# Gated cross-attention, then a block-quantised gated feed-forward, both with residuals

A Trainium2 kernel in raw Bass, and a series of changes to it. Each change is traced through the code, then its result is given.

The kernel handles 2 × 1024 rows as 16 tiles of 128 rows. Each engine runs its own instruction stream over iterations -1 to 21, of which 7 to 12 form a `Fori` loop of three trips; different stages of several tiles are in flight in one iteration. The PE computes scores, attention values, gate and up projections, transposes and the down projection into eight PSUM banks (`psS`, `psG`, `psT`, `psO`, two each), while the scalar, vector and GpSimd engines do softmax, normalisation, activation and rounding to blocks of 16. Query, key and gate/up operands are split into a rounded part and a remainder. Counting semaphores order the engines: each stage adds a fixed number per tile, and `done` and `free` wait for the total that a given tile implies.

## The inputs

The reference program's inputs, by name, type and shape:

~~~text
x: float32 [2, 1024, 256]
ctx_1024: float32 [2, 77, 256]
g_xattn: float32 [1]
g_ffn: float32 [1]
L0_xattn_Wq: float32 [256, 256]
L0_xattn_bq: float32 [256]
L0_xattn_Wk: float32 [256, 256]
L0_xattn_bk: float32 [256]
L0_xattn_Wv: float32 [256, 256]
L0_xattn_bv: float32 [256]
L0_xattn_Wo: float32 [256, 256]
L0_xattn_bo: float32 [256]
L0_ffn_w_gate: float32 [704, 256]
L0_ffn_w_up: float32 [704, 256]
L0_ffn_w_down: float32 [256, 704]
~~~

## The kernel

This version passes the check below. Parts that the changes do not touch are left out, as marked.

~~~python
from contextlib import ExitStack
import numpy as np
import concourse.bass as bass
from concourse import mybir
F32 = mybir.dt.float32
F32R = mybir.dt.float32r
BF16 = mybir.dt.bfloat16
ALU = mybir.AluOpType
ACT = mybir.ActivationFunctionType
AX = mybir.AxisListType
P = 128
B, L, D = 2, 1024, 256
S = 77
NH, HD = 16, 16
I = 704
BLK = 16
KC = D // P
TILES = B * L // P
HPC = P // HD
GH = 4
NG = NH // GH
GW = GH * S
SC = (NH * S + P - 1) // P
SLOTS = 3
VW = HD + 1
JW = 256
JS = [min(JW, I - j * JW) for j in range((I + JW - 1) // JW)]
NJ = len(JS)
HC = (I + P - 1) // P
XB, HB = D // BLK, I // BLK
EPS = 1e-5
C0 = 1.5 * 2.0 ** 22
BELOW_1 = 1.0 - 2.0 ** -24
XQ_AT = 7
LAG = 2
FIRST_LOOP, TRIPS = 5 + LAG, 3
def head_base(c):
    return min(c * P // S, NH - SLOTS)
def constants():
    ident = np.eye(P, dtype=np.float32)
    row = np.arange(P)
    kmask = (row[:, None] // HD == np.arange(HPC)[None, :]).astype(np.float32)
    vmask = np.zeros((P, SC, SLOTS, VW), np.float32)
    for c in range(SC):
        r = c * P + row
        for j in range(SLOTS):
            vmask[:, c, j, :] = ((r // S == head_base(c) + j) & (r < NH * S))[:, None]
    return ident, kmask, vmask.reshape(P, SC * SLOTS * VW)
def build(nc, x, ctx, g_x, g_f, Wq, bq, Wk, bk, Wv, bv, Wo, bo, Wg, Wu, Wd, ident_c, kmask_c, vmask_c, out):
    with ExitStack() as st:
        def sb(name, shape, dt=F32):
            return st.enter_context(nc.sbuf_tensor(name, shape, dt))
        def sem(name):
            return st.enter_context(nc.semaphore(name))
        X = sb("X", [P, TILES * D])
        ident = sb("ident", [P, P])
        kmask = sb("kmask", [P, HPC])
        vblk = sb("vblk", [P, B, SC, SLOTS * VW])
        wq = sb("wq", [P, KC, D])
        wk = sb("wk", [P, KC, D])
        wv = sb("wv", [P, KC, D])
        wo = sb("wo", [P, KC, D])
        bqc = sb("bqc", [P, KC])
        bkc = sb("bkc", [P, KC])
        bvr = sb("bvr", [1, D])
        ones = sb("ones", [1, P])
        bo_b = sb("bo_b", [P, D])
        gbo = sb("gbo", [P, D])
# ... lines 69 to 80 left out
        kTl = sb("kTl", [P, KC, B * S])
        kh = sb("kh", [P, B, KC, HPC * S], F32R)
        kl = sb("kl", [P, B, KC, HPC * S], F32R)
        wgh = sb("wgh", [P, KC, 2 * I], F32R)
        wgl = sb("wgl", [P, KC, 2 * I], F32R)
        wdT = sb("wdT", [P, HC, D])
        PIECES = [("gu", 0, 4), ("gu", 4, 4), ("gu", 8, 3), ("dn", 0, 1), ("dn", 1, 1)]
        GU_PIECES = 3
        WMAX = 4 * D
# ... lines 90 to 117 left out
        xa = sb("xa", [P, D])
        xc = sb("xc", [P, D], BF16)
        xneg = sb("xneg", [P, D])
        xq = sb("xq", [P, 2, D])
        xqh = sb("xqh", [P, 2, KC, P], F32R)
        xql = sb("xql", [P, 2, KC, P], F32R)
        th = sb("th", [P, 2, JW])
        tg1 = sb("tg1", [P, 2, JW])
        h = sb("h", [P, 2, I])
        heat = sb("heat", [P, 4 * P], BF16)
        hm = sb("hm", [P, HB])
        hs = sb("hs", [P, 2, HB])
        hr = sb("hr", [P, 2, HB])
        ha = sb("ha", [P, 2, I])
        hc = sb("hc", [P, 2, I], BF16)
        hq = sb("hq", [P, 2, HC * P])
        hT = sb("hT", [P, 2, HC * P])
        psS = [st.enter_context(nc.psum_tensor(f"psS{b}", [P, 512], F32)) for b in range(2)]
        psG = [st.enter_context(nc.psum_tensor(f"psG{b}", [P, 512], F32)) for b in range(2)]
        psT = [st.enter_context(nc.psum_tensor(f"psT{b}", [P, 512], F32)) for b in range(2)]
        psO = [st.enter_context(nc.psum_tensor(f"psO{b}", [P, 512], F32)) for b in range(2)]
        X_PAIRS = [0, 1, 2, 4, TILES // 2]
        l_x = [sem(f"l_x{k}") for k in range(len(X_PAIRS) - 1)]
        l_first = sem("l_first")
        (l_ctx, l_ident, l_wk, l_wq, l_wv, l_wo, l_vmask, l_bk, l_gates, l_bq, l_kmask, l_bv, l_bo, l_gate, l_up,
         l_down) = [sem(n) for n in ("l_ctx", "l_ident", "l_wk", "l_wq", "l_wv", "l_wo", "l_vmask", "l_bk", "l_gates",
                                     "l_bq", "l_kmask", "l_bv", "l_bo", "l_gate", "l_up", "l_down")]
        (s_fill, s_const, s_rows, s_cT, s_cTs, s_kT, s_kTs, s_ksp, s_kl, s_v, s_vs, s_vr, s_vb, s_tg,
         s_gbo) = [sem(n) for n in ("s_fill", "s_const", "s_rows", "s_cT", "s_cTs", "s_kT", "s_kTs", "s_ksp",
                                    "s_kl", "s_v", "s_vs", "s_vr", "s_vb", "s_tg", "s_gbo")]
        s_heat = sem("s_heat")
        s_kh = [sem(f"s_kh{b}") for b in range(B)]
        (w_max, w_scale, w_inv, w_a, w_c, w_t, w_r, w_q, w_T, w_hi, w_lo, w_dT, w_ds) = [
            sem(n) for n in ("w_max", "w_scale", "w_inv", "w_a", "w_c", "w_t", "w_r", "w_q", "w_T", "w_hi",
                             "w_lo", "w_dT", "w_ds")]
        (q_st, q_mv, q_ve, q_rstd, q_xn, q_xg, q_xnT, q_xnTs, q_q, q_hi, q_lo) = [
            sem(n) for n in ("q_st", "q_mv", "q_ve", "q_rstd", "q_xn", "q_xg", "q_xnT", "q_xnTs", "q_q", "q_hi", "q_lo")]
        s_sc, s_mx, s_ex, s_px = sem("s_sc"), sem("s_mx"), sem("s_ex"), sem("s_px")
        (b_pT, b_pTs, b_pv, b_rc, b_at, b_atT, b_atTs, b_wo, b_x1, b_st, b_mv, b_ve, b_rstd, b_xn, b_max,
         b_scale, b_inv, b_a, b_c, b_t, b_r, b_q) = [
            sem(n) for n in ("b_pT", "b_pTs", "b_pv", "b_rc", "b_at", "b_atT", "b_atTs", "b_wo", "b_x1",
                             "b_st", "b_mv", "b_ve", "b_rstd", "b_xn", "b_max", "b_scale", "b_inv", "b_a", "b_c",
                             "b_t", "b_r", "b_q")]
        LAST = TILES - 1
        PARTS = [(j * JW, j * JW + w, range(j * JW // P, (j * JW + w + P - 1) // P)) for j, w in enumerate(JS)]
        z_step = [sem(f"z_step{k}") for k in range(len(PARTS))]
        z_c, z_q, z_hT, z_hTs = [sem(n) for n in ("z_c", "z_q", "z_hT", "z_hTs")]
        c_xT, c_hi, c_lo, c_gu, c_th, c_t1, c_h = [sem(n) for n in ("c_xT", "c_hi", "c_lo", "c_gu", "c_th", "c_t1", "c_h")]
        (d_max, d_scale, d_inv, d_hr, d_a, d_c, d_cb, d_t, d_r, d_q, d_hT, d_hTs, d_dn, d_out, d_st) = [
            sem(n) for n in ("d_max", "d_scale", "d_inv", "d_hr", "d_a", "d_c", "d_cb", "d_t", "d_r", "d_q", "d_hT", "d_hTs",
                             "d_dn", "d_out", "d_st")]
        def live(n):
            return not isinstance(n, int) or 0 <= n < TILES
        def done(eng, s, per, n, k=None):
            if not isinstance(n, int) or n >= 0:
                eng.wait_ge(s, per * n + (per if k is None else k))
        def done_apart(eng, s, per, n, col):
            done(eng, s, per, n)
            eng.memset(scratch[:, col:col + 1], 0.0)
        def free(eng, *readers):
            for s, per, n, k in readers:
                if live(n):
                    return done(eng, s, per, n, k)
        def just(i, k):
            return isinstance(i, int) and i == k
        def Xt(n):
            return X[:, n * D:(n + 1) * D] if isinstance(n, int) else X[:, bass.ds(n * D, D)]
        def blocks(ap):
            return ap.rearrange("p (b k) -> p b k", k=BLK)
        def per_block(ap, nb):
            return ap.unsqueeze(2).to_broadcast([P, nb, BLK])
        def run(eng, iteration):
            for i in range(-1, FIRST_LOOP):
                iteration(i, i % 2)
            with eng.Fori(0, TRIPS) as t:
                iteration(2 * t + FIRST_LOOP, FIRST_LOOP % 2)
                iteration(2 * t + FIRST_LOOP + 1, (FIRST_LOOP + 1) % 2)
            for i in range(FIRST_LOOP + 2 * TRIPS, TILES + 4 + LAG):
                iteration(i, i % 2)
        Z_BANKS = (psT[0], psT[1], psS[1])
        def hidden_banks(n):
            return (psS[1], psS[0]) if just(n, LAST - 2) or just(n, LAST - 1) else (psT[1], psT[0])
# ... lines 200 to 204 left out
        W_BANKS = [(k, lo, min(lo + 4 * P, 2 * I)) for lo in range(0, 2 * I, 4 * P) for k in range(KC)]
# ... lines 206 to 212 left out
        NC = I // P
        R = I - NC * P
# ... lines 215 to 217 left out
        def _(sp):
            sp.dma_start(ctxs[:, :, :], ctx.rearrange("b s d -> s b d")).then_inc(l_ctx, 16)
            sp.dma_start(ident[:, :], ident_c).then_inc(l_ident, 16)
            xv = x.rearrange("b (t p) d -> p t b d", p=P)
            Xv = X[:, :].rearrange("p (t b d) -> p t b d", b=B, d=D)
            def load_x(k):
                a, e = X_PAIRS[k:k + 2]
                for b in range(B):
                    sp.dma_start(Xv[:, a:e, b], xv[:, a:e, b]).then_inc(l_first if (k, b) == (0, 0) else l_x[k], 16)
            sp.dma_start(wk[:, :, :], Wk.rearrange("(k p) n -> p k n", p=P)).then_inc(l_wk, 16)
            load_x(0)
            sp.dma_start(wq[:, :, :], Wq.rearrange("(k p) n -> p k n", p=P)).then_inc(l_wq, 16)
            sp.dma_start(wv[:, :, :], Wv.rearrange("(k p) n -> p k n", p=P)).then_inc(l_wv, 16)
            sp.dma_start(bvr[:, :], bv.rearrange("(a d) -> a d", a=1)).then_inc(l_bv, 16)
            sp.dma_start(gv[0:R, NC], Wg[NC * P:I, :]).then_inc(l_up, 16)
            sp.dma_start(gv[R:P, NC], Wu[0:P - R, :]).then_inc(l_up, 16)
            sp.dma_start(gv[:, NC + 1:], Wu[P - R:I, :].rearrange("(c p) d -> p c d", p=P)).then_inc(l_up, 16)
            load_x(1)
            for b in range(B):
                sp.dma_start(vblk[:, b].rearrange("p c v -> p (c v)"), vmask_c).then_inc(l_vmask, 16)
            sp.dma_start(wo[:, :, :], Wo.rearrange("(k p) n -> p k n", p=P)).then_inc(l_wo, 16)
            sp.dma_start(wraw[:, 2 * I * D // P:].rearrange("p (m h) -> p m h", m=KC),
                         Wd.rearrange("(m p) h -> p m h", p=P)).then_inc(l_down, 16)
            for k in range(2, len(l_x)):
                load_x(k)
            ov = out.rearrange("b (t p) d -> p t b d", p=P)
            def iteration(i, par):
                n, b = i - 4 - LAG, par
                if live(n):
                    done(sp, d_out, 1, n)
                    if isinstance(n, int):
                        dst = ov[:, n // 2, b, :]
                    else:
                        dst = ov[:, bass.ds(n // 2, 1), b, :].rearrange("p t d -> p (t d)")
                    sp.dma_start(dst, Xt(n)).then_inc(d_st, 16)
            run(sp, iteration)
            sp.wait_ge(d_st, 16 * TILES)
        @block.scalar
        def _(act):
            act.dma_start(bkc[:, :], bk.rearrange("(k p) -> p k", p=P), allow_slow_non_contiguous=True).then_inc(l_bk, 16)
            act.dma_start(kmask[:, :], kmask_c).then_inc(l_kmask, 16)
            act.dma_start(bqc[:, :], bq.rearrange("(k p) -> p k", p=P), allow_slow_non_contiguous=True).then_inc(l_bq, 16)
            act.dma_start(gates[:, 0:1], g_x.rearrange("(a d) -> a d", a=1).to_broadcast([P, 1])).then_inc(l_gates, 16)
            act.dma_start(gates[:, 1:2], g_f.rearrange("(a d) -> a d", a=1).to_broadcast([P, 1])).then_inc(l_gates, 16)
            act.dma_start(gv[:, 0:NC], Wg[0:NC * P, :].rearrange("(c p) d -> p c d", p=P)).then_inc(l_gate, 16)
            act.dma_start(bo_b[:, :], bo.rearrange("(a d) -> a d", a=1).to_broadcast([P, D])).then_inc(l_bo, 16)
            def gate_tanh():
                act.wait_ge(l_gates, 32)
                act.activation(tg[:, :], gates[:, :], ACT.Tanh).then_inc(s_tg, 1)
            def values_out(b):
                act.wait_ge(s_v, B)
                act.activation(vs[:, b], psO[1][0:S, b * D:(b + 1) * D], ACT.Copy).then_inc(s_vs, 1)
# ... lines 270 to 296 left out
            def exps(n, p, g):
# ... lines 298 to 300 left out
                for k in range(GH):
# ... lines 302 to 304 left out
                    if hd == 8 * P // S:
                        ins.then_inc(s_px, 1)
                ins.then_inc(s_ex, 1)
            def xn_out(n, p):
                done(act, q_xnT, 1, n)
                done(act, q_q, 1, n - 2)
                act.activation(xnT[:, p], psT[1][:, 0:KC * P], ACT.Copy).then_inc(q_xnTs, 1)
# ... lines 312 to 326 left out
            def att_out(n, p):
                done(act, b_atT, 1, n)
                done(act, b_wo, 1, n - 2)
                act.activation(attT[:, p], psT[1][:, 0:KC * P], ACT.Copy).then_inc(b_atTs, 1)
            def x_hi(n, p):
                done(act, c_xT, 1, n)
                done(act, c_gu, NJ, n - 2)
                act.activation(xqh[:, p].rearrange("p k t -> p (k t)"), psT[0][:, 0:KC * P], ACT.Copy).then_inc(c_hi, 1)
            def h_magic(n, p):
                done(act, d_a, 1, n)
                done(act, d_r, 1, n - 2)
                act.activation(hc[:, p], ha[:, p], ACT.Abs, scale=2.0 ** 22).then_inc(d_c, 1)
# ... lines 339 to 345 left out
            def last_out(k, p):
                act.wait_ge(z_hT, k + 1)
                a, m = PARTS[k][2][0] * P, len(PARTS[k][2]) * P
                act.activation(hT[:, p, a:a + m], Z_BANKS[k][:, 0:m], ACT.Copy).then_inc(z_hTs, 1)
            def last_magic(k, p):
                lo, hi, _ = PARTS[k]
                act.wait_ge(z_step[k], 4)
                act.activation(hc[:, p, lo:hi], ha[:, p, lo:hi], ACT.Abs, scale=2.0 ** 22).then_inc(z_c, 1)
            def x_magic(n):
                done(act, b_a, 1, n)
                done(act, b_r, 1, n - 1)
                act.activation(xc[:, :], xa[:, :], ACT.Abs, scale=2.0 ** 22).then_inc(b_c, 1)
            def tanh(n, p, j):
                done(act, c_gu, NJ, n, j + 1)
                act.activation(th[:, (p + j) % 2, 0:JS[j]], psG[(p + j) % 2][:, 0:JS[j]], ACT.Tanh,
                               scale=0.5).then_inc(c_th, 1)
# ... lines 362 to 434 left out
        def _(dve):
# ... lines 436 to 453 left out
            def keys_rounded():
                dve.wait_ge(s_kTs, KC)
                dve.tensor_copy(kTh[:, :, :], kT[:, :, :]).then_inc(s_ksp, 1)
            def keys_rest():
                dve.wait_ge(s_ksp, 1)
                dve.tensor_tensor(kTl[:, :, :], kT[:, :, :], kTh[:, :, :].bitcast(F32), ALU.subtract).then_inc(s_ksp, 1)
# ... lines 460 to 467 left out
            def values_mask(b):
# ... lines 469 to 471 left out
                dve.tensor_tensor(v4, psG[b][:, 0:SC * SLOTS * HD].rearrange("p (c h v) -> p c h v", h=SLOTS, v=HD),
                                  v4, ALU.mult).then_inc(s_vb, 1)
            def weights_scale(k):
                at, w, nb = wpiece(k)
# ... lines 476 to 482 left out
                dve.tensor_reduce(m, blocks(wraw[:, at:at + w]), AX.X, ALU.max,
                                  apply_absolute_value=True).then_inc(w_max, 1)
                dve.wait_ge(w_max, k + 1)
                if k >= 2:
# ... lines 487 to 491 left out
                if k >= 2:
                    dve.wait_ge(w_a, k - 1)
                dve.tensor_scalar(r, m, BELOW_1, None, ALU.mult).then_inc(w_inv, 1)
            def weights_add(k):
                at, w, nb = wpiece(k)
# ... lines 497 to 504 left out
            def weights_lo(t):
                k, lo, hi = W_BANKS[t]
                dve.wait_ge(w_hi, t + 1)
                for r0, r1, to in w_parts(lo, hi):
                    ins = dve.tensor_tensor(wgl[:, k, to:to + r1 - r0], psG[t % 2][:, r0 - lo:r1 - lo],
                                            wgh[:, k, to:to + r1 - r0].bitcast(F32), ALU.subtract)
                ins.then_inc(w_lo, 1)
            def norm_q_stats(n, p):
                if just(n, 0):
# ... lines 514 to 520 left out
            def norm_q_mean(n, p):
                done_apart(dve, q_st, 1, n, p)
                dve.bn_aggr(mv1[:, p], st1[:, p]).then_inc(q_mv, 1)
# ... lines 524 to 528 left out
            def maxima(n, p, g):
                done(dve, s_sc, NG, n, g + 1)
                dve.tensor_reduce(negmax[:, p, g * GH:(g + 1) * GH],
                                  psS[g % 2][:, 0:GW].rearrange("p (h s) -> p h s", s=S), AX.X, ALU.max,
                                  negate=True).then_inc(s_mx, 1)
            def gated(n, p, j):
                k, w = (p + j) % 2, JS[j]
# ... lines 536 to 545 left out
            def h_max(n, p, j):
                done(dve, c_h, NJ, n, j + 1)
                a, w = j * JW, JS[j]
                dve.tensor_reduce(hm[:, a // BLK:(a + w) // BLK], blocks(h[:, p, a:a + w]), AX.X, ALU.max,
                                  apply_absolute_value=True).then_inc(d_max, 1)
            def h_scale(n, p):
                done(dve, d_max, NJ, n)
# ... lines 553 to 558 left out
            def h_floor(n, p):
                done(dve, d_c, 1, n)
                dve.tensor_scalar(hc[:, p], hc[:, p], C0, None, ALU.max).then_inc(d_cb, 1)
            def h_add(n, p):
                done(dve, d_cb, 1, n)
                dve.tensor_tensor(ha[:, p], hc[:, p], ha[:, p], ALU.add).then_inc(d_t, 1)
# ... lines 565 to 568 left out
            def last_scale(k, p):
# ... lines 570 to 574 left out
                done(dve, d_scale, 1, LAST - 1)
                dve.tensor_reduce(m, blocks(hv), AX.X, ALU.max, apply_absolute_value=True).then_inc(z_step[k], 1)
                dve.wait_ge(z_step[k], 1)
                dve.tensor_scalar(sc, m, 1.0 / 6.0, 1e-12, ALU.mult, ALU.max).then_inc(z_step[k], 1)
# ... lines 579 to 583 left out
            def last_round(k, p):
                lo, hi, _ = PARTS[k]
                a, c = ha[:, p, lo:hi], hc[:, p, lo:hi]
                dve.wait_ge(z_c, k + 1)
                dve.scalar_tensor_tensor(out=a, in0=c, scalar=C0, in1=a, op0=ALU.max, op1=ALU.add).then_inc(z_step[k], 1)
                dve.wait_ge(z_step[k], 5)
                dve.scalar_tensor_tensor(out=a, in0=c, scalar=C0, in1=a, op0=ALU.max,
                                         op1=ALU.subtract).then_inc(z_step[k], 1)
                dve.wait_ge(z_step[k], 6)
                done(dve, d_hT, 2, LAST - 2)
                dve.tensor_tensor(blocks(hq[:, p, lo:hi]), blocks(a), per_block(hs[:, p, lo // BLK:hi // BLK], (hi - lo) // BLK),
                                  ALU.mult).then_inc(z_q, 1)
            def q_rest(n, p):
                if just(n, 0):
                    dve.wait_ge(l_bq, 16)
                done(dve, q_hi, KC, n)
                for k in range(KC):
                    dve.scalar_tensor_tensor(out=ql[:, p, k], in0=psO[0][:, k * P:(k + 1) * P],
                                             scalar=bqc[:, k:k + 1], in1=qh[:, p, k].bitcast(F32), op0=ALU.add,
                                             op1=ALU.subtract).then_inc(q_lo, 1)
            def gate_bias():
                dve.wait_ge(s_tg, 1)
                dve.wait_ge(l_bo, 16)
                dve.tensor_scalar(gbo[:, :], bo_b[:, :], tg[:, 0:1], None, ALU.mult).then_inc(s_gbo, 1)
            def x_lo(n, p):
                done(dve, c_hi, 1, n)
# ... lines 610 to 612 left out
            def att_norm(n, p):
                o = psO[1][:, 0:NH * VW].rearrange("p (h v) -> p h v", v=VW)
                done(dve, b_pv, 1, n)
                dve.reciprocal(rsum[:, p], o[:, :, HD]).then_inc(b_rc, 1)
                done(dve, b_rc, 1, n)
                done(dve, b_atT, 1, n - 2)
                dve.tensor_tensor(att[:, p].rearrange("p (h v) -> p h v", v=HD), o[:, :, 0:HD],
                                  rsum[:, p].unsqueeze(2).to_broadcast([P, NH, HD]), ALU.mult).then_inc(b_at, 1)
            def x1_sum(n, p):
                done(dve, b_wo, 1, n)
                done(dve, q_xg, 1, n)
                dve.scalar_tensor_tensor(out=Xt(n), in0=psO[0][:, 0:D], scalar=tg[:, 0:1], in1=Xt(n), op0=ALU.mult,
                                         op1=ALU.add).then_inc(b_x1, 1)
            def x1_stats(n, p):
                done_apart(dve, b_x1, 1, n, 2 + p)
                dve.bn_stats(st2[:, p], Xt(n)).then_inc(b_st, 1)
            def x1_mean(n, p):
                done_apart(dve, b_st, 1, n, 4 + p)
                dve.bn_aggr(mv2[:, p], st2[:, p]).then_inc(b_mv, 1)
            def x1_norm(n, p):
                done(dve, b_rstd, 1, n)
                if isinstance(n, int):
                    done(dve, b_a, 1, n - 1)
                dve.tensor_scalar(xn2[:, :], Xt(n), mv2[:, p, 0:1], rstd2[:, p:p + 1], ALU.subtract,
                                  ALU.mult).then_inc(b_xn, 1)
            def x_max(n):
                done(dve, b_xn, 1, n)
                dve.tensor_reduce(xm[:, :], blocks(xn2[:, :]), AX.X, ALU.max,
                                  apply_absolute_value=True).then_inc(b_max, 1)
            def x_scale(n):
                done(dve, b_max, 1, n)
                if isinstance(n, int):
                    done(dve, b_q, 1, n - 1)
                dve.tensor_scalar(xs[:, :], xm[:, :], 1.0 / 6.0, 1e-12, ALU.mult, ALU.max).then_inc(b_scale, 1)
            def x_inv(n):
                done(dve, b_scale, 1, n)
                dve.reciprocal(xr[:, :], xs[:, :]).then_inc(b_inv, 1)
            def x_a(n):
                done(dve, b_inv, 1, n)
                dve.scalar_tensor_tensor(out=blocks(xa[:, :]), in0=blocks(xn2[:, :]), scalar=BELOW_1,
                                         in1=per_block(xr[:, :], XB), op0=ALU.mult, op1=ALU.mult).then_inc(b_a, 1)
            def x_add(n):
                done(dve, b_c, 1, n)
# ... lines 656 to 661 left out
            def x_quant(n, p):
                done(dve, b_r, 1, n)
                done(dve, c_xT, 1, n - 2)
                dve.tensor_tensor(blocks(xq[:, p]), blocks(xneg[:, :]), per_block(xs[:, :], XB),
                                  ALU.mult).then_inc(b_q, 1)
            def iteration(i, par):
                pq, ps, pb, pc, pd = [(par + k) % 2 for k in (1, 0, 1, 0, 1)]
# ... lines 669 to 786 left out
            keys_bias()
            keys_rounded()
            norm_q_apply(0, 0)
            keys_rest()
            keys(0)
            weights_scale(0)
            run(dve, iteration)
        @block.gpsimd
        def _(pool):
            pool.memset(heat[:, :], 0.0).then_inc(s_heat, 1)
            pool.memset(mhalf[:, :], -0.5).then_inc(s_const, 1)
            pool.memset(eps[:, :], EPS).then_inc(s_const, 1)
            pool.memset(below1[:, :], BELOW_1).then_inc(s_const, 1)
            pool.wait_ge(s_const, 3)
            def rstd(s_in, s_ve, s_out, s_used, mv, ve, out_, n, p):
                done(pool, s_in, 1, n)
                pool.tensor_tensor(ve[:, p:p + 1], mv[:, p, 1:2], eps[:, :], ALU.add).then_inc(s_ve, 1)
                done(pool, s_ve, 1, n)
                done(pool, s_used, 1, n - 2)
                pool.tensor_tensor(out_[:, p:p + 1], ve[:, p:p + 1], mhalf[:, :], ALU.pow).then_inc(s_out, 1)
            def keys_lo(b):
                pool.wait_ge(s_ksp, 2)
                pool.wait_ge(l_kmask, 16)
                for k in range(KC):
                    ins = pool.tensor_tensor(kl[:, b, k].rearrange("p (h s) -> p h s", s=S),
                                             kTl[:, k, b * S:(b + 1) * S].unsqueeze(1).to_broadcast([P, HPC, S]),
                                             kmask[:, :].unsqueeze(2).to_broadcast([P, HPC, S]), ALU.mult)
                ins.then_inc(s_kl, 1)
            def weights_a(k):
# ... lines 816 to 826 left out
            def h_quant(n, p):
                done(pool, d_t, 1, n)
                pool.tensor_tensor(ha[:, p], hc[:, p], ha[:, p], ALU.subtract).then_inc(d_r, 1)
                done(pool, d_r, 1, n)
                done(pool, d_hT, 2, n - 2)
                pool.tensor_tensor(blocks(hq[:, p, 0:I]), blocks(ha[:, p]), per_block(hs[:, p], HB),
                                   ALU.mult).then_inc(d_q, 1)
# ... lines 834 to 876 left out
        def _(pe):
            def context_T():
                pe.wait_ge(l_ctx, 16)
                pe.wait_ge(l_ident, 16)
                for k in range(KC):
                    for b in range(B):
                        at = (k * B + b) * S
                        ins = pe.transpose(psT[0][:, at:at + S], ctxs[:, b, k * P:(k + 1) * P], ident[0:S, 0:S])
                ins.then_inc(s_cT, 1)
            def spin(o):
                for _ in range(2):
                    pe.matmul(o[:, :], heat[:, 0:P], heat[:, :], start=True, stop=True)
            def spin_start():
                pe.wait_ge(s_heat, 1)
                spin(psS[0])
            def spin_scores(n, g):
                free(pe, *(((s_ex, NG, n, g - 1),) if g >= 2 else ((s_ex, NG, n - 1, g + 3),)))
                spin(psS[g % 2])
            def spin_weights(t):
                if t < B:
                    pe.wait_ge(s_vb, t + 1)
                if t >= 2:
                    pe.wait_ge(w_lo, t - 1)
                spin(psG[t % 2])
            def keys_proj():
                pe.wait_ge(s_cTs, 1)
                pe.wait_ge(l_wk, 16)
                for m in range(KC):
                    for k in range(KC):
                        ins = pe.matmul(psT[1][:, m * B * S:(m + 1) * B * S], wk[:, k, m * P:(m + 1) * P],
                                        ctxT[:, k].rearrange("p b s -> p (b s)"), start=(k == 0), stop=(k == KC - 1))
                ins.then_inc(s_kT, 1)
            def values_in(b):
                if b == 0:
                    pe.wait_ge(l_wv, 16)
                    pe.wait_ge(l_bv, 16)
                    pe.wait_ge(s_fill, 4)
                o = psO[1][0:S, b * D:(b + 1) * D]
                for k in range(KC):
                    pe.matmul(o, ctxT[:, k, b], wv[:, k, :], start=(k == 0), stop=False)
                pe.matmul(o, ones[:, 0:S], bvr[:, :], start=False, stop=True).then_inc(s_v, 1)
            def values_rows(b):
                if b == 0:
                    pe.wait_ge(s_rows, 1)
                    pe.wait_ge(s_vs, B)
                for c in range(SC):
                    hb, r = head_base(c) * HD, c * P % S
                    ins = pe.matmul(psG[b][:, c * SLOTS * HD:(c + 1) * SLOTS * HD], rows[:, r:r + P],
                                    vs[:, b, hb:hb + SLOTS * HD], start=True, stop=True)
                ins.then_inc(s_vr, 1)
            def weights_T(t):
                k, lo, hi = W_BANKS[t]
                pe.wait_ge(w_q, lo // (4 * P) + 1)
                if t < B:
                    pe.wait_ge(s_vb, t + 1)
                if t >= 2:
                    pe.wait_ge(w_lo, t - 1)
                for r in range(lo, hi, P):
                    at = r // P * D + k * P
                    ins = pe.transpose(psG[t % 2][:, r - lo:r - lo + P], wraw[:, at:at + P], ident[:, :])
                ins.then_inc(w_T, 1)
            def weights_dT(t):
                pe.wait_ge(w_q, len(PIECES))
                if t < 2:
                    pe.wait_ge(w_lo, len(W_BANKS) - 1 + t)
                else:
                    pe.wait_ge(w_ds, t - 1)
                for c in range(2 * t, 2 * t + 2):
# ... lines 945 to 950 left out
            def scores(n, p, g):
                k, at = g // 2, (g % 2) * GW
                if g % 2 == 0:
                    done(pe, q_hi, KC, n, k + 1)
                if g == 0 and just(n, p):
                    pe.wait_ge(s_kh[p], 1)
                if g >= 2:
                    done(pe, s_ex, NG, n, g - 1)
                else:
                    done(pe, s_ex, NG, n - 1, g + 3)
                o, hi, lo = psS[g % 2][:, 0:GW], kh[:, p, k, at:at + GW], kl[:, p, k, at:at + GW]
                pe.matmul(o, qh[:, p, k], hi, start=True, stop=False)
                if g % 2 == 0:
                    done(pe, q_lo, KC, n, k + 1)
                pe.matmul(o, ql[:, p, k], hi, start=False, stop=False)
                if g == 0 and just(n, p):
                    pe.wait_ge(s_kl, p + 1)
                pe.matmul(o, qh[:, p, k], lo, start=False, stop=True).then_inc(s_sc, 1)
            def gate_up(n, p, j):
                if j == 0:
# ... lines 971 to 995 left out
            DOWN = [*range(4, HC), *range(4)]
            def down(p, c, first, last):
                return pe.matmul(psO[1][:, 0:D], hT[:, p, c * P:(c + 1) * P], wdT[:, c, :], start=(c == first),
                                 stop=(c == last))
# ... lines 1000 to 1003 left out
            def xn_T(n, p):
                done(pe, q_xn, 1, n)
                if just(n, 0):
                    pe.wait_ge(s_kTs, KC)
                free(pe, (d_hTs, 2, n - 5 - LAG, 1), (b_atTs, 1, n - 3, 1), (q_xnTs, 1, n - 1, 1))
                turn(psT[1], xn[:, p], KC).then_inc(q_xnT, 1)
# ... lines 1010 to 1019 left out
            def probs_T(n, p, part):
                if part == 1:
                    done(pe, s_px, 1, n)
                else:
                    done(pe, s_ex, NG, n, (2, 0, NG)[part])
                if part == 0:
                    free(pe, (c_lo, 1, n - 2 - LAG, 1), (b_pTs, 3, n - 1, 2))
                    turn(psT[0], probs[:, p], 4).then_inc(b_pT, 1)
                elif part == 1:
                    free(pe, (d_hTs, 2, n - 3 - LAG, 2), (b_pTs, 3, n, 1))
                    turn(psT[0], probs[:, p, 4 * P:8 * P], 4).then_inc(b_pT, 1)
                else:
                    free(pe, (q_xnTs, 1, n + 2, 1), (d_hTs, 2, n - 3 - LAG, 1))
                    turn(psT[1], probs[:, p, 8 * P:], 2).then_inc(b_pT, 1)
            def values_a(n, p):
                free(pe, (d_out, 1, n - 3 - LAG, 1), (b_at, 1, n - 1, 1))
                values(n, p, 0, XQ_AT)
            def values_b(n, p):
                values(n, p, XQ_AT, SC).then_inc(b_pv, 1)
# ... lines 1039 to 1042 left out
            def attention_out(n, p):
                if just(n, 0):
                    pe.wait_ge(l_wo, 16)
                done(pe, b_atTs, 1, n)
                free(pe, (q_lo, KC, n + 2, KC), (b_x1, 1, n - 1, 1))
                for k in range(KC):
                    ins = pe.matmul(psO[0][:, 0:D], attT[:, p, k * P:(k + 1) * P], wo[:, k, :], start=(k == 0),
                                    stop=(k == KC - 1))
                ins.then_inc(b_wo, 1)
            def x_T(n, p):
                done(pe, b_q, 1, n)
                if just(n, LAST):
                    done(pe, c_lo, 1, n - 1)
                else:
                    free(pe, (b_pTs, 3, n + 1 + LAG, 2), (d_hTs, 2, n - 2, 2))
                turn(psT[0], xq[:, p], KC).then_inc(c_xT, 1)
            def hidden_T(n, p, part):
                bank = hidden_banks(n)[part]
                done(pe, d_q, 1, n)
                if just(n, LAST - 2):
                    done(pe, s_ex, NG, LAST)
                elif just(n, LAST - 1):
                    done(pe, d_hTs, 2, n - 1, part + 1)
                elif part == 0:
                    free(pe, (b_atTs, 1, n + 2 + LAG, 1), (d_hTs, 2, n - 1, 1))
                else:
                    free(pe, (b_pTs, 3, n + 3 + LAG, 1), (c_lo, 1, n + 1, 1), (d_hTs, 2, n - 1, 2))
                a, m = [(4, 2), (0, 4)][part]
                turn(bank, hq[:, p, a * P:(a + m) * P], m).then_inc(d_hT, 1)
            def down_all(n, p):
                free(pe, (b_at, 1, n + 2 + LAG, 1), (d_out, 1, n - 1, 1))
                for c in DOWN:
                    if c == DOWN[0]:
# ... lines 1076 to 1080 left out
            def last_T(k, p):
                if k == 0:
                    done(pe, c_lo, 1, LAST)
                elif k == 1:
                    done(pe, b_atTs, 1, LAST)
                else:
                    done(pe, d_hTs, 2, LAST - 1, 1)
                pe.wait_ge(z_q, k + 1)
                chunks = PARTS[k][2]
                turn(Z_BANKS[k], hq[:, p, chunks[0] * P:], len(chunks)).then_inc(z_hT, 1)
            def last_down(k, p):
                if k == 0:
                    done(pe, d_out, 1, LAST - 1)
                pe.wait_ge(z_hTs, k + 1)
                for c in PARTS[k][2]:
                    ins = down(p, c, 0, HC - 1)
                if k == len(PARTS) - 1:
                    ins.then_inc(d_dn, 1)
            def iteration(i, par):
                pq, ps, pb, pc, pd = [(par + k) % 2 for k in (1, 0, 1, 0, 1)]
                if live(i + 1):
                    xn_T(i + 1, pq)
                if live(i - 1):
                    probs_T(i - 1, pb, 1)
                if just(i, 0):
                    spin_scores(0, 0)
                    spin_scores(0, 0)
                if just(i, 1):
                    spin_scores(1, 0)
                    spin_scores(1, 0)
                if just(i, 2):
                    spin_scores(2, 0)
                    spin_scores(2, 0)
                if just(i, 3):
                    spin_scores(3, 0)
                    spin_scores(3, 0)
                if just(i, 4):
                    spin_scores(4, 0)
                    spin_scores(4, 0)
                if live(i):
                    scores(i, ps, 0)
                if just(i, 0):
                    spin_scores(0, 1)
                    spin_scores(0, 1)
                if just(i, 1):
                    spin_scores(1, 1)
                    spin_scores(1, 1)
                if just(i, 2):
                    spin_scores(2, 1)
                    spin_scores(2, 1)
                if just(i, 3):
                    spin_scores(3, 1)
                    spin_scores(3, 1)
                if just(i, 4):
                    spin_scores(4, 1)
                    spin_scores(4, 1)
                if live(i):
                    scores(i, ps, 1)
                if live(i - 1):
                    probs_T(i - 1, pb, 2)
                if live(i + 1):
                    q_proj(i + 1, pq)
                if just(i, -1):
                    values_in(0)
                    values_in(1)
                if just(i, 0):
                    values_rows(0)
                if just(i, 1):
                    spin_weights(2)
                    spin_weights(2)
                    spin_weights(3)
                    spin_weights(3)
                if just(i, 1):
                    weights_T(2)
                    weights_T(3)
                if live(i - 1):
                    values_a(i - 1, pb)
                if just(i, 2):
                    weights_dT(0)
                    weights_dT(1)
                    weights_dT(2)
                if live(i - 2 - LAG):
                    x_T(i - 2 - LAG, pc)
                if live(i - 1):
                    values_b(i - 1, pb)
                if just(i, 0):
                    spin_scores(0, 2)
                    spin_scores(0, 2)
                if just(i, 1):
                    spin_scores(1, 2)
                    spin_scores(1, 2)
                if just(i, 2):
                    spin_scores(2, 2)
                    spin_scores(2, 2)
                if just(i, 3):
                    spin_scores(3, 2)
                    spin_scores(3, 2)
                if just(i, 4):
                    spin_scores(4, 2)
                    spin_scores(4, 2)
                if live(i):
                    scores(i, ps, 2)
                if live(i - 2 - LAG):
                    gate_up(i - 2 - LAG, pc, 0)
                if just(i, 0):
                    values_rows(1)
                if live(i - 1):
                    att_T(i - 1, pb)
                if live(i - 2 - LAG):
                    gate_up(i - 2 - LAG, pc, 1)
                if live(i - 1):
                    attention_out(i - 1, pb)
                if just(i, 1):
                    spin_weights(4)
                    spin_weights(4)
                    spin_weights(5)
                    spin_weights(5)
                if just(i, 1):
                    weights_T(4)
                    weights_T(5)
                if just(i, 0):
                    spin_scores(0, 3)
                    spin_scores(0, 3)
                if just(i, 1):
                    spin_scores(1, 3)
                    spin_scores(1, 3)
                if just(i, 2):
                    spin_scores(2, 3)
                    spin_scores(2, 3)
                if just(i, 3):
                    spin_scores(3, 3)
                    spin_scores(3, 3)
                if just(i, 4):
                    spin_scores(4, 3)
                    spin_scores(4, 3)
                if live(i):
                    scores(i, ps, 3)
                if live(i):
                    probs_T(i, ps, 0)
                if just(i, 0):
                    spin_weights(0)
                    spin_weights(0)
                    spin_weights(1)
                    spin_weights(1)
                if just(i, 0):
                    weights_T(0)
                    weights_T(1)
                if live(i - 3 - LAG) and not just(i - 3 - LAG, LAST):
                    hidden_T(i - 3 - LAG, pd, 0)
                if live(i - 2 - LAG):
                    gate_up(i - 2 - LAG, pc, 2)
                if live(i - 3 - LAG) and not just(i - 3 - LAG, LAST):
                    hidden_T(i - 3 - LAG, pd, 1)
                if live(i - 3 - LAG) and not just(i - 3 - LAG, LAST):
                    down_all(i - 3 - LAG, pd)
                if just(i - 3 - LAG, LAST):
                    last_T(0, pd)
                    last_down(0, pd)
                    last_T(1, pd)
                    last_down(1, pd)
                    last_T(2, pd)
                    last_down(2, pd)
            spin_start()
            spin_start()
            spin_start()
            spin_start()
            spin_start()
            spin_start()
            spin_start()
            spin_start()
            context_T()
            spin_start()
            spin_start()
            spin_start()
            keys_proj()
            spin_start()
            spin_start()
            spin_start()
            spin_start()
            spin_start()
            spin_start()
            spin_start()
            spin_start()
            spin_start()
            run(pe, iteration)
_INS = ["x", "ctx_1024", "g_xattn", "g_ffn", "L0_xattn_Wq", "L0_xattn_bq", "L0_xattn_Wk", "L0_xattn_bk",
        "L0_xattn_Wv", "L0_xattn_bv", "L0_xattn_Wo", "L0_xattn_bo", "L0_ffn_w_gate", "L0_ffn_w_up", "L0_ffn_w_down"]
def kernel(**inputs):
    import concourse.bacc as bacc
    from concourse.bass_utils import run_bass_kernel_spmd
    nc = bacc.Bacc("TRN2", target_bir_lowering=False, num_devices=1)
    arrays, args = {}, []
    given = [(n, np.ascontiguousarray(inputs[n])) for n in _INS]
    given += list(zip(("ident", "kmask", "vmask"), constants()))
    for name, a in given:
        arrays[f"in_{name}"] = a
        args.append(nc.dram_tensor(f"in_{name}", a.shape, mybir.dt.from_np(a.dtype), kind="ExternalInput").ap())
    args.append(nc.dram_tensor("out_x", (B, L, D), F32, kind="ExternalOutput").ap())
# ... lines 1279 to 1281 left out
~~~

## The check

Each version is built for the chip and then run in the instruction-level simulator with its race detector on. The run must end, and the outputs must be finite and agree with the reference within bounds. A version can fail by a data race (a PSUM bank conflict among them), a semaphore race, a deadlock, NaN or inf, wrong values, a read of memory that it has not written, or a refusal by the build. The simulator fills memory that was never written with NaN and refuses most reads of bytes that still belong to an earlier tile.

## Change 1, to the kernel above

~~~diff
--- before.py
+++ after.py
@@ -1146,11 +1146,6 @@
                 if just(i, 0):
                     values_rows(0)
                 if just(i, 1):
-                    spin_weights(2)
-                    spin_weights(2)
-                    spin_weights(3)
-                    spin_weights(3)
-                if just(i, 1):
                     weights_T(2)
                     weights_T(3)
                 if live(i - 1):
~~~

The change deletes the four `spin_weights` calls, for banks 2 and 3, that ran before `weights_T(2)` and `weights_T(3)` when `i` is 1. Two things are to be checked: whether `weights_T` itself waits on `w_lo` for the earlier readers of `psG[0]` and `psG[1]`, and whether no later reader of those banks depends on columns that only the deleted matmuls wrote.

`weights_T(t)` fills `psG[t % 2]`, so entries 2 and 3 of `W_BANKS` reuse the banks of entries 0 and 1. For `t >= 2` it runs `pe.wait_ge(w_lo, t - 1)`, which is 1 for entry 2 and 2 for entry 3. `weights_lo(t)` adds one to `w_lo` on its last subtraction out of `psG[t % 2]`, after `dve.wait_ge(w_hi, t + 1)`. The Trainium skill's PSUM page calls the vector queue strict FIFO, so counts 1 and 2 mean that the reads of banks 0 and 1 are over. For these entries `spin_weights` waited for the same two numbers and nothing else.

A spin wrote zeros to all 512 columns. Entries 2 and 3 run from `lo` 512 to `hi` 1024, so `for r in range(lo, hi, P):` makes four transposes of 128 columns, at offsets 0, 128, 256 and 384. Those cover all 512 columns, and they stood directly behind the deleted matmuls in the PE stream. Every zero was overwritten before its bank had a proper reader, so the later reads find the same transposes.

Verdict: it passes the check.

Result: the version passed the check.

## Change 2, to the kernel above

~~~diff
--- before.py
+++ after.py
@@ -17,6 +17,7 @@
 KC = D // P
 TILES = B * L // P
 HPC = P // HD
+H = P // 2
 GH = 4
 NG = NH // GH
 GW = GH * S
@@ -39,7 +40,7 @@
 def constants():
     ident = np.eye(P, dtype=np.float32)
     row = np.arange(P)
-    kmask = (row[:, None] // HD == np.arange(HPC)[None, :]).astype(np.float32)
+    kmask = (row[:, None] // HD % GH == np.arange(HPC)[None, :] % GH).astype(np.float32)
     vmask = np.zeros((P, SC, SLOTS, VW), np.float32)
     for c in range(SC):
         r = c * P + row
@@ -56,6 +57,7 @@
         ident = sb("ident", [P, P])
         kmask = sb("kmask", [P, HPC])
         vblk = sb("vblk", [P, B, SC, SLOTS * VW])
+        wkd = sb("wkd", [P, KC, 2 * KC, 2, H])
         wq = sb("wq", [P, KC, D])
         wk = sb("wk", [P, KC, D])
         wv = sb("wv", [P, KC, D])
~~~

The change adds a constant `H`, declares a new SBUF buffer `wkd`, and computes `kmask` from head indices taken modulo `GH`. Two things are to be checked: whether `wkd` fits in SBUF beside the other buffers, and whether the new `kmask` still leaves each head's columns of `kh` and `kl` nonzero only on that head's own partitions.

`wkd` holds 2 · 4 · 2 · 64 = 1,024 fp32 values, 4,096 bytes per partition, where the Trainium skill's SBUF page gives 224 KiB. The printed declarations add up to about 121 KiB. The diff gives `wkd` no instruction, so it moves no value.

`HD` is 16, `HPC` 8 and `GH` 4. With `row[:, None] // HD == np.arange(HPC)[None, :]`, column c of `kmask` was 1 on partitions 16c to 16c + 15 only. With both sides taken modulo 4, column 0 is 1 on partitions 0 to 15 and also on 64 to 79, which belong to head 4. Each column now selects 32 partitions. `keys_lo` multiplies `kTl` by `kmask[:, :].unsqueeze(2)`, so head 0's 77 columns of `kl` keep head 4's rows, and `kh`, with the same `HPC * S` columns, needs the same mask, in lines left out.

`pe.matmul(o, qh[:, p, k], hi, start=True, stop=False)` contracts over all 128 partitions, with no slice by head. The logit for head 0 becomes q0·k0 + q4·k4, and likewise for pairs 1/5, 2/6 and 3/7 in both chunks. All 16 heads take their softmax over two heads' sums, so the output is finite and wrong.

Verdict: it gives wrong values.

Result: the version gave wrong values.

~~~text
output 0 (2, 1024, 256): relative error 2.104e-01 (under 2e-2 is asked for); farthest at (1, 112, 167): -0.9639147520065308 for 0.5910170674324036
~~~

## Change 3, to the kernel above

~~~diff
--- before.py
+++ after.py
@@ -590,7 +590,8 @@
                 dve.scalar_tensor_tensor(out=a, in0=c, scalar=C0, in1=a, op0=ALU.max,
                                          op1=ALU.subtract).then_inc(z_step[k], 1)
                 dve.wait_ge(z_step[k], 6)
-                done(dve, d_hT, 2, LAST - 2)
+                if k == 0:
+                    done(dve, d_hT, 2, LAST - 2)
                 dve.tensor_tensor(blocks(hq[:, p, lo:hi]), blocks(a), per_block(hs[:, p, lo // BLK:hi // BLK], (hi - lo) // BLK),
                                   ALU.mult).then_inc(z_q, 1)
             def q_rest(n, p):
@@ -631,8 +632,6 @@
                 dve.bn_aggr(mv2[:, p], st2[:, p]).then_inc(b_mv, 1)
             def x1_norm(n, p):
                 done(dve, b_rstd, 1, n)
-                if isinstance(n, int):
-                    done(dve, b_a, 1, n - 1)
                 dve.tensor_scalar(xn2[:, :], Xt(n), mv2[:, p, 0:1], rstd2[:, p:p + 1], ALU.subtract,
                                   ALU.mult).then_inc(b_xn, 1)
             def x_max(n):
@@ -641,8 +640,6 @@
                                   apply_absolute_value=True).then_inc(b_max, 1)
             def x_scale(n):
                 done(dve, b_max, 1, n)
-                if isinstance(n, int):
-                    done(dve, b_q, 1, n - 1)
                 dve.tensor_scalar(xs[:, :], xm[:, :], 1.0 / 6.0, 1e-12, ALU.mult, ALU.max).then_inc(b_scale, 1)
             def x_inv(n):
                 done(dve, b_scale, 1, n)
~~~

The change limits the `d_hT` wait in `last_round` to part 0 and drops the `b_a` wait from `x1_norm` and the `b_q` wait from `x_scale`. Two things are to be checked: whether part 0's wait precedes and covers the `hq` writes of the later parts, and whether remaining waits order `x_a(n-1)` and `x_quant(n-1)` before `xn2` and `xs` are overwritten.

`done(dve, d_hT, 2, LAST - 2)` waits for 2 · 13 + 2 = 28, a number without `k` in it. `hidden_T` adds one per part, so 28 covers both reads of tile 13, the last user of tile 15's `hq` slot. `last_round(k)` waits `z_c` for k + 1 and adds one to `z_q`; `last_T(k)` waits `z_q` for k + 1 and turns part k's own chunks. That account fits only the order 0, 1, 2, so part 0's wait stands ahead of all three `hq` writes in the DVE stream.

`x_a` raises `b_a` and `x_quant` raises `b_q`, both on the DVE, so each dropped line made the DVE wait for itself. Such a wait passes only if its producer is earlier in the stream: `x_a(n-1)` precedes `x1_norm(n)`, and `x_quant(n-1)` precedes `x_scale(n)`. The `isinstance(n, int)` guard already left both waits out of the `Fori`, and the read-after-write waits on `b_xn`, `b_max`, `b_scale` and `b_inv` stay.

Verdict: it passes the check.

Result: the version passed the check.
